# A change to a kernel

A Trainium2 kernel in raw Bass. Each change is traced through the code before it is run; then its result is given, and at the end why.

## The inputs

From the reference program:

~~~python
kernel_name = 'mk_xattn_ffn_d2_seqx_r4_5add20'
~~~

The reference program's inputs, by name, type and shape:

~~~text
x: float32 [4, 512, 256]
ctx_1024: float32 [4, 512, 256]
L0_xattn_W_diff: float32 [256, 256]
L0_xattn_b_diff: float32 [256]
L0_xattn_ln_g: float32 [256]
L0_xattn_ln_b: float32 [256]
L0_xattn_W1: float32 [1024, 256]
L0_xattn_b1: float32 [1024]
L0_xattn_W2: float32 [256, 1024]
L0_xattn_b2: float32 [256]
L0_ffn_W_in: float32 [256, 256]
L0_ffn_b_in: float32 [256]
L0_ffn_W_gate: float32 [256, 8]
L0_ffn_b_gate: float32 [8]
L0_ffn_W1: float32 [8, 256, 1024]
L0_ffn_b1: float32 [8, 1024]
L0_ffn_W2: float32 [8, 1024, 256]
L0_ffn_b2: float32 [8, 256]
L0_ffn_W_out: float32 [256, 256]
L0_ffn_b_out: float32 [256]
L1_xattn_Wq: float32 [256, 256]
L1_xattn_bq: float32 [256]
L1_xattn_Wk: float32 [256, 256]
L1_xattn_bk: float32 [256]
L1_xattn_Wv: float32 [256, 256]
L1_xattn_bv: float32 [256]
L1_xattn_Wo: float32 [256, 256]
L1_xattn_bo: float32 [256]
L1_ffn_w_red: float32 [256, 16]
L1_ffn_wg: float32 [8, 16]
L1_ffn_W1: float32 [8, 256, 512]
L1_ffn_b1: float32 [8, 512]
L1_ffn_W2: float32 [8, 512, 256]
L1_ffn_b2: float32 [8, 256]
~~~

## The kernel

This version passes the check below. Parts that the changes do not touch are left out, as marked.

~~~python
import numpy as np
import concourse.bass as bass
from concourse import mybir
from contextlib import ExitStack
F32 = mybir.dt.float32
F32R = mybir.dt.float32r
F16 = mybir.dt.float16
I32 = mybir.dt.int32
U32 = mybir.dt.uint32
ALU = mybir.AluOpType
ACT = mybir.ActivationFunctionType
AX = mybir.AxisListType
NB, TB, P, D = 4, 4, 128, 256
NT = NB * TB
S = 512
E = 8
TOK = 256
SUB = TOK // P
N0 = (2 * NT * P + E * (TOK - 1)) // TOK
N1 = (NT * P + E * (TOK - 1)) // TOK
H0, H1 = 1024, 512
NH, HD = 16, 16
WS = 64.0
VS = 64.0
LNES = float(np.log(1024.0))
class Queue:
    def __init__(self, sem):
        self.sem, self.n, self.items = sem, 0, []
    def __call__(self, fn, *waits, inc=True):
        self.items.append((fn, flat(waits), inc))
        if inc:
            self.n += 1
            return (self.sem, self.n)
        return None
    def last(self):
        return (self.sem, self.n)
    def play(self, eng):
        seen = {}
        for fn, waits, inc in self.items:
            for sem, value in waits:
                if value > seen.get(sem.name, 0):
                    eng.wait_ge(sem, value)
                    seen[sem.name] = value
            made = fn(eng)
            if inc:
                made.then_inc(self.sem, 1)
def flat(waits):
    out = []
    for w in waits:
        if w is None:
            continue
        if isinstance(w, list):
            out += flat(w)
        else:
            out.append(w)
    return out
class Buf:
    def __init__(self, ap, rel=None):
        self.ap, self.rel = ap[(slice(None),) * len(ap.shape)], rel or []
class Ring:
    def __init__(self, aps):
        self.bufs, self.at = [Buf(a) for a in aps], 0
    def take(self):
        b = self.bufs[self.at % len(self.bufs)]
        self.at += 1
        return b
def build(nc, a, out, stop=4):
    ctx = ExitStack()
    with ctx:
        base = [nc.sbuf_base + (-nc.sbuf_base) % 64]
        names = [0]
        def at(off, shape, dt=F32):
            names[0] += 1
            return nc.alloc_sbuf_tensor_at(f"t{names[0]}", shape, dt, offset=off)
        def size(shape, dt):
            n = 2 if dt == F16 else 4
            for s in shape[1:]:
                n *= s
            return n + (-n) % 32
        class Zone:
            def __init__(self, start, length):
                self.start, self.end, self.at = start, start + length, start
            def __call__(self, *shape, dt=F32):
                t = at(self.at, list(shape), dt)
                self.at += size(shape, dt)
                assert self.at <= self.end, (shape, self.at - self.end)
                return t
            def reset(self):
                self.at = self.start
        class Zones:
            def __init__(self, *zones):
                self.zones = zones
            def __call__(self, *shape, dt=F32):
                n = size(shape, dt)
                for z in self.zones:
                    if z.at + n <= z.end:
                        return z(*shape, dt=dt)
                raise AssertionError(("no room", shape, [z.end - z.at for z in self.zones]))
        def sem(name):
            return ctx.enter_context(nc.semaphore(name))
        K = 1024
        b0 = base[0]
        PZ = Zone(b0, 40 * K)
        WA = Zone(PZ.end, 20 * K)
        SZ = Zone(WA.end, 19 * K)
        MZ = Zone(SZ.end, 128 * K)
        assert MZ.end <= nc.sbuf_usable_end, (MZ.end, nc.sbuf_usable_end)
        T = Queue(sem("s_pe"))
        V = Queue(sem("s_dve"))
        A = Queue(sem("s_act"))
        G = Queue(sem("s_pool"))
        Y = Queue(None)
        chans = {}
        def dma(q, name, o, i, *waits):
            if name not in chans:
                chans[name] = [sem("d_" + name), 0]
            c = chans[name]
            c[1] += 16
            s, v = c[0], c[1]
            q(lambda e: e.dma_start(o, i).then_inc(s, 16), *waits, inc=False)
            return (s, v)
        def everyone():
            return [T.last(), V.last(), A.last(), G.last()] + [(c[0], c[1]) for c in chans.values()]
        PB = [ctx.enter_context(nc.psum_tensor(f"pb{i}", [128, 1024], F32)) for i in range(4)]
        def banks(ids):
            return Ring([PB[i // 2][:, i % 2 * 512:i % 2 * 512 + 512] for i in ids])
        def pairs(ids):
            return Ring([PB[i][:, :] for i in ids])
        def held(rings, toks):
            for r in rings:
                for b in r.bufs:
                    b.rel = toks
        X = PZ(128, NT, D)
# ... lines 134 to 148 left out
        U = PZ(128, 128)
# ... lines 150 to 161 left out
        def bcast(n):
            return a[n].partition_broadcast(128)
        def loads_a():
            dma(Y, "wa", WdT[:, :, :], a["WdT"])
            dma(Y, "wa", W1T[:, :, :], a["W1T"])
            dma(Y, "wa", W2T[:, :, :], a["W2T"])
            dma(Y, "wa", pp[:, :], a["pp"])
            for i, n in enumerate(["L0_xattn_ln_g", "L0_xattn_ln_b", "L0_xattn_b_diff", "L0_xattn_b2", "L0_ffn_b_out",
                                   "L1_xattn_bo", "L1_xattn_bv"]):
                t = dma(Y, "wa", bc[:, i, :], bcast(n))
            return t
        def loads_b():
            dma(Y, "wb", Win[:, :, :], a["Win"])
            dma(Y, "wb", bin_[:, :], bcast("L0_ffn_b_in"))
            dma(Y, "wb", Wg[:, :, :], a["Wg"])
            dma(Y, "wb", bgate[:, :], bcast("L0_ffn_b_gate"))
            dma(Y, "wb", U[:, :], a["U"])
            dma(Y, "wb", io8[:, :], a["io8"])
            dma(Y, "wb", ioj[:, :], a["ioj"])
            dma(Y, "wb", Wout[:, :, :], a["Wout"])
            return dma(Y, "wb", b1m[:, :], a["b1m0"])
        t_oneset = V(lambda e: e.memset(ones[:, :], 1.0))
        t_idh = V(lambda e: e.tensor_copy(identh[:, :], ident[:, :]), ld["ident"])
        def vts(o, i, s1, s2, o0, o1, *w):
            return V(lambda e: e.tensor_scalar(o, i, s1, s2, o0, o1), *w)
        def vtt(o, x, y, op, *w, q=None):
            return (q or V)(lambda e: e.tensor_tensor(o, x, y, op), *w)
        def vstt(o, x, s, y, o0, o1, *w):
            return V(lambda e: e.scalar_tensor_tensor(out=o, in0=x, scalar=s, in1=y, op0=o0, op1=o1), *w)
        def vcopy(o, i, *w):
            return V(lambda e: e.tensor_copy(o, i), *w)
        def act(o, i, f, *w, bias=0.0, scale=1.0, accum=None):
            if accum is None:
                return A(lambda e: e.activation(o, i, f, bias=bias, scale=scale), *w)
            return A(lambda e: e.activation(o, i, f, bias=bias, scale=scale, accum_out=accum), *w)
        def acopy(o, i, *w):
            return act(o, i, ACT.Copy, *w)
        def mm(o, l, r, st, sp, *w, inc=False, skip=False):
            return T(lambda e: e.matmul(o, l, r, start=st, stop=sp, skip_group_check=skip), *w, inc=inc)
        def tr(o, i, idn, *w, inc=False):
            return T(lambda e: e.transpose(o, i, idn), *w, inc=inc)
        smalls = []
        def rsqrt(v, n, tmp, *w, parts=128):
            y, i1, t1, hv = (tmp[0:parts, k * n:(k + 1) * n] for k in range(4))
            c = V(lambda e: e.tensor_single_scalar(i1.bitcast(I32), v.bitcast(I32), 1, ALU.logical_shift_right), *w)
            vts(hv, v, -0.5, None, ALU.mult, ALU.bypass)
            c = V(lambda e: e.tensor_scalar(y.bitcast(I32), i1.bitcast(I32), -1.0, float(0x5f3759df), ALU.mult, ALU.add), c)
            for _ in range(4):
                c = vtt(t1, y, hv, ALU.mult, c)
                c = vtt(t1, t1, y, ALU.mult, c)
                c = vstt(y, t1, 1.5, y, ALU.add, ALU.mult, c)
            return y, c
        def ln_stats(tiles, zone, *w):
            n = len(tiles)
            st, mv, ve, tmp = zone(128, n, 6), zone(128, n, 2), zone(128, n), zone(128, 4 * n)
            for i, t in enumerate(tiles):
                wi = w[0][i] if isinstance(w[0], list) and len(w[0]) == n and len(w) == 1 else list(w)
                s = V(lambda e, i=i, t=t: e.bn_stats(st[:, i, :], t), wi)
            for i in range(n):
                g = V(lambda e, i=i: e.bn_aggr(mv[:, i, :], st[:, i, :]), s)
            c = vts(ve[:, :], mv[:, :, 1], 1e-5, None, ALU.add, ALU.bypass, g)
            y, c = rsqrt(ve[:, :], n, tmp[:, :], c)
            return [(mv[:, i, 0:1], y[:, i:i + 1]) for i in range(n)], c
        def weave(*gens):
            gens = [g for g in gens if g is not None]
            while gens:
                for g in list(gens):
                    if next(g, gens) is gens:
                        gens.remove(g)
        def beside(main, side, rate):
            due = 0.0
            for _ in main:
                due += rate
                while due >= 1:
                    due -= 1
                    next(side, None)
            weave(side)
        def chain(*gens):
            for g in gens:
                yield from g
        def keep(g, box):
            box += (yield from g)
# ... lines 244 to 246 left out
        LNZ = Zone(SZ.start, 8 * K)
        CT = [Buf(MZ(128, 4, D + 1)) for _ in range(2)]
        Q = [Buf(MZ(128, 4, D)) for _ in range(2)]
        TQ, TC, LQ, LC = (Buf(MZ(128, 4, D)) for _ in range(4))
        DT = [Buf(MZ(128, 2, S)) for _ in range(2)]
        LT = [Buf(MZ(128, 2, S)) for _ in range(2)]
        ET = [Buf(MZ(128, 4, S)) for _ in range(2)]
        UB = Ring([MZ(128, D)[:, :] for _ in range(2)])
        UT = Ring([MZ(128, 2, 128)[:, :, :] for _ in range(2)])
        HT = [Buf(MZ(128, 2, S)) for _ in range(2)]
        gt_at = MZ.at
        GT = Ring([MZ(128, S)[:, :] for _ in range(16)])
        XB = [Buf(MZ(128, 4, D))]
# ... lines 260 to 262 left out
        def transpose4(ring, tiles, evac, *w):
            k = ring.take()
            for i, t in enumerate(tiles):
                tok = tr(k.ap[:, i * 128:(i + 1) * 128], t, ident[:, :], k.rel, ld["ident"], *w, inc=i == len(tiles) - 1)
            tok = evac(k.ap, tok)
            k.rel = [tok]
            return tok
# ... lines 270 to 305 left out
        def s_exp(b):
            s = st[b]
            for mc in range(4):
                k = bS.take()
                for c in range(2):
                    tok = mm(k.ap, LT[b % 2].ap[:, c, mc * 128:(mc + 1) * 128], DT[b % 2].ap[:, c, :], c == 0, c == 1,
                             s["e"], k.rel, inc=c == 1)
                te = act(ET[b % 2].ap[:, mc, :], k.ap, ACT.Exp, tok, ET[b % 2].rel, scale=-1.0 / 16)
                k.rel = [te]
            DT[b % 2].rel = LT[b % 2].rel = [tok]
            s["te"] = te
# ... lines 317 to 401 left out
        UZ = [Buf(MZ(128, 4, D)) for _ in range(1)] * 2
        kd = nc.dram_tensor("kd", (NB, 2, 128, 2, S), F32, kind="Internal").ap()
        qd = nc.dram_tensor("qd", (NB, 2, 128, 2, S), F32, kind="Internal").ap()
        md = nc.dram_tensor("md", (NB, NH, S), F32, kind="Internal").ap()
        vd = nc.dram_tensor("vd", (NB, 128, 4, NH, 64), F16, kind="Internal").ap()
        tkd, tvd = {}, {}
        def project(ring, hl, src, wi, bi, c, *w):
            k = ring.take()
            for kk in range(2):
                tok = mm(k.ap, Wqkv[:, wi, kk, c * 128:(c + 1) * 128], src[:, kk, :], kk == 0, kk == 1, *w, k.rel, t_wc,
                         inc=kk == 1)
            hi = hl.ap[:, 0, c, :]
            th = act(hi, k.ap, ACT.Identity, tok, hl.rel, t_wa, bias=pp[:, bi + c:bi + c + 1])
            tl = vstt(hl.ap[:, 1, c, :], k.ap, pp[:, bi + c:bi + c + 1], hi.bitcast(F32), ALU.add, ALU.subtract, th, hl.rel)
            k.rel = [tl]
            return th, tl
        def kv(b):
            ct = KVC.take()
            tct = dma(Y, f"ctt{b % 2}", ct.ap, a["ctxT"][b], ct.rel)
# ... lines 421 to 441 left out
        KVC = Ring([gz(128, 2, S) for _ in range(2)])
        KHL = Buf(gz(128, 2, 2, S, dt=F32R))
        VAB = Buf(gz(128, 4, NH, 64, dt=F16))
        VF = Ring([gz(128, D) for _ in range(2)])
# ... lines 446 to 456 left out
        def finish():
            ov = out.rearrange("b (t p) d -> p (b t) d", p=128)
            t = dma(Y, "out", ov, X[:, :, :], everyone())
            Y(lambda e: e.wait_ge(*t), inc=False)
        def emit():
            block = ctx.enter_context(nc.Block())
            @block.sync
            def _(eng):
                Y.play(eng)
            @block.gpsimd
            def _(eng):
                G.play(eng)
            @block.scalar
            def _(eng):
                A.play(eng)
            @block.vector
            def _(eng):
                V.play(eng)
            @block.tensor
            def _(eng):
                T.play(eng)
# ... lines 478 to 481 left out
        bar = everyone()
        buf0 = nc.dram_tensor("buf0", (N0 * TOK, 2 * D), F16, kind="Internal").ap()
        obuf0 = nc.dram_tensor("obuf0", (N0 * TOK, D), F32, kind="Internal").ap()
        def zero_rows(buf, n, zone, *w):
            zt = zone(128, 2 * D, dt=F16)
            tz = V(lambda e: e.memset(zt[:, :], 0.0), *w)
            return dma(Y, buf.tensor.name, buf.rearrange("(j p) d -> p j d", p=128),
                       zt[:, :].unsqueeze(1).to_broadcast([128, n * SUB, 2 * D]), tz)
        class Weights:
            def __init__(self, zone, e1, e2):
                self.w1h, self.w1l = zone(128, e1, dt=F16), zone(128, e1, dt=F16)
                self.w2h, self.w2l = zone(128, e2, dt=F16), zone(128, e2, dt=F16)
                self.t1, self.t2 = [], []
        CH = 1024
        def split_weights(src, hi, lo, n, ring, tag, *w):
            toks = []
            for i in range(n // CH):
                s = ring.take()
                r = slice(i * CH, (i + 1) * CH)
                td = dma(Y, f"{tag}{ring.at % len(ring.bufs)}", s.ap, src[:, r], s.rel, *w)
                th = act(hi[:, r], s.ap, ACT.Copy, td, *w, scale=WS)
                tl = vstt(lo[:, r], s.ap, WS, hi[:, r], ALU.mult, ALU.subtract, th, td)
                s.rel = [tl]
                toks = [tl]
                yield
            return toks
        def routing(ns, idx, nt_max, zone, *w):
            O = [zone(128, NT, E) for _ in range(ns)]
            M = O[0] if ns == 1 else zone(128, NT, E)
            C = [zone(128, NT, E) for _ in range(2)]
# ... lines 512 to 527 left out
            for i, sh in enumerate((1, 2, 4, 8)):
                nx = C[i % 2]
                vcopy(nx[:, 0:sh, :], cur[:, 0:sh, :], c)
                c = vtt(nx[:, sh:, :], cur[:, sh:, :], cur[:, 0:NT - sh, :], ALU.add, c)
                cur = nx
            V(lambda e: e.tensor_scalar(smi[:, :].bitcast(I32), cur[:, NT - 1, :], float(TOK - 1), None, ALU.add, ALU.bypass), c)
            c = V.last()
            c = V(lambda e: e.tensor_single_scalar(smi[:, :].bitcast(I32), smi[:, :].bitcast(I32), 8, ALU.logical_shift_right), c)
            c = vcopy(sm[:, 0, :], smi[:, :].bitcast(I32), c)
            p = 0
            for i, sh in enumerate((1, 2, 4)):
                vcopy(sm[:, i + 1, 0:sh], sm[:, p, 0:sh], c)
                c = vtt(sm[:, i + 1, sh:], sm[:, p, sh:], sm[:, p, 0:E - sh], ALU.add, c)
                p = i + 1
            vtt(sm[:, 4, :], sm[:, 3, :], sm[:, 0, :], ALU.subtract, c)
            ce = vtt(cmp[:, :, :], sm[0:1, 3, :].unsqueeze(1).to_broadcast([1, nt_max, E]),
                     ioj[0:1, 0:nt_max].unsqueeze(2).to_broadcast([1, nt_max, E]), ALU.is_le, c)
            ce = V(lambda e: e.tensor_reduce(tef[:, :], cmp[:, :, :], AX.X, ALU.add), ce)
            return O, M, C, cur, tot, tmp, sm, k1, ce, tef, tei, pf, pi, c
        def positions(ns, r, hc):
# ... lines 548 to 551 left out
            te = vts(tei[2][:, :].bitcast(I32), tef[:, :], float(E - 1), float(D), ALU.min, ALU.mult, ce)
            c = vtt(tmp[:, :, :], cur[:, :, :], tot[:, :, :], ALU.subtract, c)
            c = vtt(tmp[:, :, :], k1.ap[:, 0:128].rearrange("p (t e) -> p t e", e=E), tmp[:, :, :], ALU.add, c)
            k1.rel = [c]
            c = vstt(tmp[:, :, :], sm[:, 4, :].unsqueeze(1).to_broadcast([128, NT, E]), float(TOK), tmp[:, :, :],
                     ALU.mult, ALU.add, c)
            for s in range(ns):
                o = C[s % 2]
                c2 = vtt(o[:, :, :], O[s][:, :, :], tmp[:, :, :], ALU.mult, c)
                c2 = V(lambda e, s=s, o=o: e.tensor_reduce(pf[:, s, :], o[:, :, :], AX.X, ALU.add), c2)
                c2 = vcopy(pi[:, s, :].bitcast(U32), pf[:, s, :], c2)
            return pi, tei, te, c2
        def scatter(buf, rows, pi, ns, tag, *w):
            for t in range(NT):
                for s in range(ns):
                    name = tag
                    chans.setdefault(name, [sem("d_" + name) if name not in chans else chans[name][0], 0])
                    ch = chans[name]
                    ch[1] += 16
                    G(lambda e, t=t, s=s, ch=ch: e.indirect_dma_start(
                        out=buf, out_offset=bass.IndirectOffsetOnAxis(ap=pi[:, s, t:t + 1].bitcast(U32), axis=0),
                        in_=rows[:, t, :], in_offset=None).then_inc(ch[0], 16), *w, inc=False)
            return (ch[0], ch[1])
        def experts(zone, buf, obuf, n, HC, W, func, b1m, b2m, tei, tag, *w):
# ... lines 576 to 587 left out
            regs = {}
            def reg(q, key, src, top):
                def go(e):
                    regs[key] = e.value_load(src, min_val=0, max_val=top)
                q(go, *w, inc=False)
            def load(j):
# ... lines 594 to 602 left out
                xx = xt.take()
                ev = vcopy(xx.ap, kh, tok, xx.rel)
                k.rel = [ev]
                return xx, ev
            nxt = load(0)
            tout = None
            for j in range(n):
                xx, ev = nxt
# ... lines 611 to 614 left out
                for g in range(HC // 2):
# ... lines 616 to 627 left out
                    for h2 in range(2):
                        hc = 2 * g + h2
                        ta = A(lambda e, m=m, k=k, h2=h2, hc=hc, j=j: e.activation(
                            m.ap[:, h2, :], k.ap[:, h2 * TOK:(h2 + 1) * TOK], func,
                            bias=b1m[:, bass.ds(regs["a", j] + hc, 1)], scale=1.0 / WS), tok, m.rel)
                    k.rel = [ta]
                    h, l = mh.take(), ml.take()
                    th = vcopy(h.ap, m.ap, ta, h.rel)
                    tl = vtt(l.ap, m.ap, h.ap, ALU.subtract, th, l.rel)
                    m.rel = [tl]
                    mids.append((h, l, tl))
# ... lines 639 to 642 left out
                for s in range(SUB):
                    k = bD.take()
                    i, last = 0, HC * 3 - 1
                    for hc in range(HC):
                        h, l, tl = mids[hc // 2]
                        for src, ww in ((h, W.w2h), (l, W.w2h), (h, W.w2l)):
                            tok = T(lambda e, k=k, src=src, hc=hc, s=s, ww=ww, i=i, j=j, last=last: e.matmul(
                                k.ap[:, 0:D], src.ap[:, hc % 2, s * 128:(s + 1) * 128],
                                ww[:, bass.ds(regs["t", j] + hc * D, D)], start=i == 0, stop=i == last),
                                tl, k.rel, W.t2, inc=i == last)
                            i += 1
                    tv = V(lambda e, o2=o2, k=k, s=s, j=j: e.scalar_tensor_tensor(
# ... lines 655 to 660 left out
                o2.rel = [to]
                tout = ([tout] if tout else []) + [to] if j >= n - 2 else None
            return [t for t in flat(tout)]
        def gather(obuf, pi, s, t, dst, name, *w):
            chans.setdefault(name, [sem("d_" + name) if name not in chans else chans[name][0], 0])
            ch = chans[name]
            ch[1] += 16
            G(lambda e: e.indirect_dma_start(
                out=dst, out_offset=None, in_=obuf,
                in_offset=bass.IndirectOffsetOnAxis(ap=pi[:, s, t:t + 1].bitcast(U32), axis=0)).then_inc(ch[0], 16),
                *w, inc=False)
            return (ch[0], ch[1])
# ... lines 673 to 675 left out
        LNZ = Zone(SZ.start, 19 * K)
        HLz = Zone(WA.start, 20 * K)
        HL = HLz(128, NT, 2 * D, dt=F16)
        b2m0 = LNZ(128, E * D)
        SRZ = Zone(LNZ.at, 8 * K)
        SR = Ring([LNZ(128, CH)[:, :] for _ in range(2)])
        tr0 = Zone(MZ.start + 96 * K, 32 * K)
        XN, XT_, HF, HT_ = (Buf(tr0(128, 4, D), bar) for _ in range(4))
# ... lines 684 to 695 left out
        def moe_pre(b):
            sc, tk = ln_stats([X[:, 4 * b + t, :] for t in range(4)], lnz2, bar)
            for t in range(4):
                c = vts(XN.ap[:, t, :], X[:, 4 * b + t, :], *sc[t], ALU.subtract, ALU.mult, tk, XN.rel)
            yield
            xt4 = XT_.ap[:, :, :].rearrange("p a n -> p (a n)").rearrange("p (c n) -> p c n", c=2)
            for c2 in range(2):
                ev = transpose4(bT, [XN.ap[:, t, c2 * 128:(c2 + 1) * 128] for t in range(4)],
                                lambda k, tok: acopy(xt4[:, c2, :], k, tok, XT_.rel), c)
            XN.rel = [T.last()]
            yield
            for t in range(4):
                k = bY.take()
                for c2 in range(2):
                    tok = mm(k.ap[:, 0:D], xt4[:, c2, t * 128:(t + 1) * 128], Win[:, c2, :], c2 == 0, c2 == 1, ev, t_wb,
                             k.rel, inc=c2 == 1)
                th = vtt(HF.ap[:, t, :], k.ap[:, 0:D], bin_[:, :], ALU.add, tok, HF.rel)
                k.rel = [th]
            XT_.rel = [tok]
            yield
            hs = HL[:, 4 * b:4 * b + 4, :]
            tc_ = acopy(hs[:, :, 0:D], HF.ap[:, :, :], th)
            tl = vtt(hs[:, :, D:2 * D], HF.ap[:, :, :], hs[:, :, 0:D], ALU.subtract, tc_)
            ht4 = HT_.ap[:, :, :].rearrange("p a n -> p (a n)").rearrange("p (c n) -> p c n", c=2)
            for c2 in range(2):
                ev = transpose4(bT, [HF.ap[:, t, c2 * 128:(c2 + 1) * 128] for t in range(4)],
                                lambda k, tok: acopy(ht4[:, c2, :], k, tok, HT_.rel), th)
            HF.rel = [T.last(), tl]
            yield
            k = bY.take()
            for t in range(4):
                for c2 in range(2):
                    tok = mm(k.ap[:, t * E:(t + 1) * E], ht4[:, c2, t * 128:(t + 1) * 128], Wg[:, c2, :], c2 == 0, c2 == 1,
                             ev, t_wb, k.rel, inc=c2 == 1)
            HT_.rel = [tok]
            lg = lgz[:, 4 * b:4 * b + 4, :]
            c = vtt(lg, k.ap[:, 0:4 * E].rearrange("p (t e) -> p t e", e=E), bgate[:, :].unsqueeze(1).to_broadcast([128, 4, E]),
                    ALU.add, tok)
            k.rel = [c]
            for t in range(4):
                tt = 4 * b + t
                cm = V(lambda e, tt=tt: e.max(top[:, tt, :], lgz[:, tt, :]), c)
            for t in range(4):
                tt = 4 * b + t
# ... lines 740 to 742 left out
        sp1 = keep(split_weights(a["w1m0"], W0.w1h, W0.w1l, E * 2 * H0, SR, "wm", bar), W0.t1)
        weave(chain(*[moe_pre(b) for b in range(NB)]), sp1)
        cis, hls = [st[b]["i"] for b in range(NB)], [st[b]["hl"] for b in range(NB)]
        c = vcopy(idxf[:, :, :], idxu[:, :, 0:2].bitcast(U32).rearrange("p t s -> p s t"), cis)
        d01 = LNZ(128, NT)
        c1 = vtt(d01[:, :], top[:, :, 1], top[:, :, 0], ALU.subtract, cis)
        c1 = act(d01[:, :], d01[:, :], ACT.Exp, c1)
        c1 = vts(ww[:, 2, :], d01[:, :], 1.0, None, ALU.add, ALU.bypass, c1)
        c1 = V(lambda e: e.reciprocal(ww[:, 0, :], ww[:, 2, :]), c1)
        tw = vtt(ww[:, 1, :], d01[:, :], ww[:, 0, :], ALU.mult, c1)
# ... lines 753 to 759 left out
        tsc = scatter(buf0, HL, pi0, 2, "sc0", tpos, hls, tzero0)
        weave(keep(split_weights(a["w2m0"], W0.w2h, W0.w2l, E * 2 * H0, SR, "wm", [tpos, te0, tw, tzero0]), W0.t2))
        SRZ.reset()
        ez = Zones(Zone(WA.start, 20 * K), Zone(LNZ.at, LNZ.end - LNZ.at), SRZ)
        te0 = experts(ez, buf0, obuf0, N0, 8, W0, ACT.Relu, b1m, b2m0, tei0, "e0", tsc, te0, tb2, t_wb, W0.t2)
        bar = everyone()
        MZ.reset()
        cz = Zone(MZ.start, 128 * K)
        GB = Ring([cz(128, 2, D)[:, :, :] for _ in range(4)])
        MO = [cz(128, 4, D) for _ in range(2)]
        MT = [Buf(cz(128, 2, S)) for _ in range(2)]
# ... lines 771 to 774 left out
        def combine(b):
            mo, mt = MO[b % 2], MT[b % 2]
            txo = vtt(X[:, 4 * b:4 * b + 4, :], X[:, 4 * b:4 * b + 4, :], bout.unsqueeze(1).to_broadcast([128, 4, D]),
                      ALU.add, bar, q=G)
            gs = []
# ... lines 780 to 785 left out
            for t in range(4):
                tt = 4 * b + t
                g, tg = gs[t]
                c = vts(mo[:, t, :], g.ap[:, 0, :], ww[:, 0, tt:tt + 1], None, ALU.mult, ALU.bypass, tg, tw, bar, st[b].get("mo"))
                c = vstt(mo[:, t, :], g.ap[:, 1, :], ww[:, 1, tt:tt + 1], mo[:, t, :], ALU.mult, ALU.add, c)
                g.rel = [c]
            for c2 in range(2):
                ev = transpose4(bT, [mo[:, t, c2 * 128:(c2 + 1) * 128] for t in range(4)],
                                lambda k, tok: acopy(mt.ap[:, c2, :], k, tok, mt.rel), c)
            st[(b + 2)] = dict(st.get(b + 2, {}), mo=T.last())
            for t in range(4):
                k = bY.take()
                for c2 in range(2):
                    tok = mm(k.ap[:, 0:D], mt.ap[:, c2, t * 128:(t + 1) * 128], Wout[:, c2, :], c2 == 0, c2 == 1, ev, k.rel,
                             t_wb, inc=c2 == 1)
                tx2 = vtt(X[:, 4 * b + t, :], k.ap[:, 0:D], X[:, 4 * b + t, :], ALU.add, tok, txo)
                k.rel = [tx2]
            mt.rel = [tok]
            return tx2
        x2 = [combine(b) for b in range(NB)]
        if stop == 2:
            finish()
            emit()
            return
        def qprep(b, *w):
            s = st3[b]
            sc, tk = ln_stats([X[:, 4 * b + t, :] for t in range(4)], AZ, *w)
            for t in range(4):
                c = vts(XN_.ap[:, t, :], X[:, 4 * b + t, :], *sc[t], ALU.subtract, ALU.mult, tk, XN_.rel)
            yield
            xt = XTR.take()
            for c2 in range(2):
                ev = transpose4(bX, [XN_.ap[:, t, c2 * 128:(c2 + 1) * 128] for t in range(4)],
                                lambda k, tok, c2=c2: vcopy(xt.ap[:, c2, :], k, tok, xt.rel), c)
                yield
            XN_.rel = [T.last()]
            s["txb"] = vtt(X[:, 4 * b:4 * b + 4, :], X[:, 4 * b:4 * b + 4, :], bo.unsqueeze(1).to_broadcast([128, 4, D]),
                           ALU.add, c, t_wa, q=G)
            for c2 in range(2):
                th, tl = project(bX, QHL, xt.ap, 0, 12, c2, ev)
                yield
            xt.rel = [T.last()]
            s["qd"] = dma(Y, f"qw{b % 2}", qd[b].rearrange("q p c n -> p q c n"), QHL.ap.bitcast(F32), th, tl)
            QHL.rel = [s["qd"]]
            yield
        def load_qk(b, which):
            s = st3[b]
            if which == "q":
                dv = QS[b % 2][:, :, :].bitcast(F32)
                src, order, tok, rel = qd[b], (0, 0, 1), s["qd"], qrel[b % 2]
            else:
                dv = KS[b % 2][:, :, :].bitcast(F32).rearrange("p (s j) n -> p j s n", j=2)
                src, order, tok, rel = kd[b], (0, 1, 0), tkd[b], krel[b % 2]
            sv = src.rearrange("q (j r b) c n -> j q r (b c) n", j=2, r=16)
            for j in range(2):
                for g in range(3):
                    r0 = 64 * j + 16 * g
                    d = dv[r0:r0 + 16] if which == "q" else dv[r0:r0 + 16, j]
                    t = dma(Y, f"{which}s{b % 2}", d, sv[j, order[g]], tok, rel)
            if which == "q":
                for j in range(2):
                    t = dma(Y, f"qs{b % 2}", QS[b % 2][64 * j + 48:64 * j + 49, :, :].bitcast(F32),
                            MT_.ap[32:33, :].bitcast(F32).unsqueeze(1).to_broadcast([1, 8, S]), tz, rel)
            s[which] = t
        def load_v(b):
            st3[b]["v"] = dma(Y, f"va{b % 2}", VA[b % 2].ap, vd[b], tvd[b], VA[b % 2].rel)
        def maxima(b):
            s, mx = st3[b], MXB[b % 2]
            for t in range(4):
                for h in range(NH):
                    k = bM.take()
                    tok = mm(k.ap, QS[b % 2][:, h // 2, t * 128:(t + 1) * 128], KS[b % 2][:, h, :],
                             True, True, s["q"], s["k"], k.rel, inc=True)
                    tm = V(lambda e, t=t, h=h, k=k: e.tensor_reduce(mx[:, t, h:h + 1], k.ap, AX.X, ALU.max), tok)
                    k.rel = [tm]
                    yield
            k = bX.take()
            for t in range(4):
                tt = tr(k.ap[0:16, t * 128:(t + 1) * 128], mx[:, t, :], ident[:, :], tm, k.rel, inc=t == 3)
            te = vts(MT_.ap[0:16, :], k.ap[0:16, :], -1.0, None, ALU.mult, ALU.bypass, tt, MT_.rel)
            k.rel = [te]
            tm = MT_.rel = [dma(Y, "md", md[b], MT_.ap[0:16, :].bitcast(F32), te)]
            for j in range(2):
                tq = dma(Y, f"qs{b % 2}", QS[b % 2][64 * j + 48:64 * j + 49, :, :].bitcast(F32),
                         md[b].rearrange("(s j) n -> j s n", j=2)[j:j + 1], tm, tok)
            s["m"] = tq
            yield
        LAG = 2
        def attend(b):
            s, va = st3[b], VA[b % 2]
            cxv = CX.ap.rearrange("p a n -> p (a n)").rearrange("p (t h d) -> p t h d", t=4, h=NH)
            pend, late = [], []
            def av(ko, j, h, kp, eh, el, th, tl):
                for i in range(2):
                    kc = 2 * kp + i
                    for e_, te in ((eh, th), (el, tl)):
                        tok = mm(ko.ap[64 * j:64 * j + 64, :], va.ap[:, kc, h, :], e_.ap[:, i, :], kc == 0 and e_ is eh,
                                 kc == 3 and e_ is el, te, s["v"], ko.rel, inc=i == 1)
                        e_.rel = [tok]
                if j == 1 and kp == 1:
                    o = OS.take()
                    ev = vcopy(o.ap, ko.ap, tok, o.rel)
                    ko.rel = [ev]
                    late.append((h // 2, o, ev))
            def norm(g, o, ev):
                k, rc = bX.take(), RC.take()
                for t in range(4):
                    tok = tr(k.ap[:, t * 128:(t + 1) * 128], o.ap[:, t * 128:(t + 1) * 128], ident[:, :], ev, k.rel, inc=t == 3)
                o.rel = [tok]
                kv = k.ap.rearrange("p (t j x) -> p t j x", t=4, j=2)
                c = V(lambda e: e.reciprocal(rc.ap[:, :, :, 0], kv[:, :, :, 16]), tok)
                dst = cxv[:, :, 2 * g:2 * g + 2, :]
                c1 = vtt(dst, kv[:, :, :, 0:16], rc.ap.to_broadcast([128, 4, 2, 16]), ALU.mult, c, CX.rel)
                tm = RD.take()
                c2 = vtt(tm.ap, kv[:, :, :, 32:48], rc.ap.to_broadcast([128, 4, 2, 16]), ALU.mult, c)
                k.rel = [c2]
                return vtt(dst, dst, tm.ap, ALU.add, c1, c2)
            n = 0
            for h in range(NH):
                if h % 2 == 0:
                    ko = bO.take()
                for kp in range(2):
                    k = bS.take()
                    for i in range(2):
                        kc = 2 * kp + i
                        tok = mm(k.ap[:, i * S:(i + 1) * S], KS[b % 2][:, h, kc * 128:(kc + 1) * 128],
                                 QS[b % 2][:, h // 2, :], True, True, s["m"], s["k"], k.rel, inc=i == 1)
                    e32, eh, el = E32.take(), EH.take(), EL.take()
                    kv = k.ap.rearrange("p (i n) -> p i n", i=2)
                    t32 = act(e32.ap, kv, ACT.Exp, tok, e32.rel, t_ln, scale=0.25, bias=ebias[:, 0:1])
                    th = act(eh.ap, kv, ACT.Exp, tok, eh.rel, scale=0.25, bias=ebias[:, 0:1])
                    k.rel = [th]
                    tl = vtt(el.ap, e32.ap, eh.ap, ALU.subtract, th, t32, el.rel, q=V if n % 4 == 3 else G)
                    e32.rel = [tl]
                    if late:
                        norm(*late.pop())
                    yield
                    pend.append((ko, h % 2, h, kp, eh, el, th, tl))
                    if len(pend) > LAG:
                        av(*pend.pop(0))
                    n += 1
                    yield
            qrel[b % 2] = krel[b % 2] = [T.last(), tok]
            while pend:
                av(*pend.pop(0))
            va.rel = [T.last()]
            yield
            while late:
                tx_ = norm(*late.pop())
            cx = CX.ap.rearrange("p a n -> p (a n)").rearrange("p (t d) -> p t d", t=4)
            ct = XTR.take()
            for c2 in range(2):
                ev = transpose4(bX, [cx[:, t, c2 * 128:(c2 + 1) * 128] for t in range(4)],
                                lambda k, tok: acopy(ct.ap[:, c2, :], k, tok, ct.rel), tx_)
            CX.rel = [T.last()]
            yield
            for t in range(4):
                k = bX.take()
                for c2 in range(2):
                    tok = mm(k.ap[:, 0:D], ct.ap[:, c2, t * 128:(t + 1) * 128], Wqkv[:, 3, c2, :], c2 == 0, c2 == 1, ev, t_wc,
                             k.rel, inc=c2 == 1)
                tx2 = vtt(X[:, 4 * b + t, :], k.ap[:, 0:D], X[:, 4 * b + t, :], ALU.add, tok, s["txb"])
                k.rel = [tx2]
                if t % 2:
                    yield
            ct.rel = [tok]
            s["x"] = tx2
        bar = everyone()
        MZ.reset()
        QS = [MZ(128, 8, S, dt=F32R) for _ in range(2)]
        KS = [MZ(128, NH, S, dt=F32R) for _ in range(2)]
        VA = [Buf(MZ(128, 4, NH, 64, dt=F16), bar) for _ in range(2)]
        AZ = Zones(Zone(WA.start, 20 * K), Zone(SZ.start, 19 * K), MZ)
        E32 = Ring([AZ(128, 2, S) for _ in range(2)])
        EH = Ring([AZ(128, 2, S, dt=F16) for _ in range(LAG + 2)])
        EL = Ring([AZ(128, 2, S, dt=F16) for _ in range(LAG + 2)])
        QHL = Buf(AZ(128, 2, 2, S, dt=F32R), bar)
        XN_, CX = Buf(AZ(128, 4, D), bar), Buf(AZ(128, 4, D), bar)
        XTR = Ring([AZ(128, 2, S) for _ in range(2)])
        MT_ = Buf(AZ(128, S, dt=F32R), bar)
        MXB = [AZ(128, 4, NH) for _ in range(2)]
        RC, RD = Ring([AZ(128, 4, 2, 1) for _ in range(2)]), Ring([AZ(128, 4, 2, 16) for _ in range(2)])
        ebias = AZ(128, 1)
        OS = Ring([at(Win_off, [128, S]), at(Wout_off, [128, S])])
        held((E32, EH, EL, XTR, OS, RC, RD), bar)
        krel, qrel = [None, None], [None, None]
        tz = V(lambda e: e.memset(MT_.ap[32:33, :].bitcast(F32), 0.0), bar)
        t1row = V(lambda e: e.memset(MT_.ap[64:65, :].bitcast(F32), 1.0), bar)
        t_ln = V(lambda e: e.memset(ebias[:, :], LNES), bar)
        for i in range(2):
            qrel[i] = [G(lambda e, i=i: e.memset(QS[i][:, :, :].bitcast(F32), 0.0), bar)]
            t0 = (V if i == 0 else G)(lambda e, i=i: e.memset(KS[i][:, :, :].bitcast(F32), 0.0), bar)
            for j in range(2):
                t0_ = dma(Y, f"one{i}", KS[i][64 * j + 48:64 * j + 49, :, :].bitcast(F32).rearrange(
                    "o (p j) n -> o p j n", j=2)[:, :, j, :],
                    MT_.ap[64:65, :].bitcast(F32).unsqueeze(1).to_broadcast([1, 8, S]), t0, t1row)
            krel[i] = [t0_]
        bX, bO, bM, bS = banks([0]), banks([1]), banks([2, 3]), pairs([2, 3])
        held((bX, bM, bS, bO), bar)
        st3 = {b: {} for b in range(NB)}
        for b in range(2):
            load_qk(b, "k")
            load_v(b)
        weave(qprep(0, bar))
        load_qk(0, "q")
        weave(chain(qprep(1, bar)), maxima(0))
        for b in range(NB):
            if b + 1 < NB:
                load_qk(b + 1, "q")
            if 1 <= b < NB - 1:
                load_qk(b + 1, "k")
                load_v(b + 1)
            beside(attend(b), chain(qprep(b + 2, bar) if b + 2 < NB else iter(()), maxima(b + 1) if b + 1 < NB else iter(())), 1.15)
        if stop == 3:
            finish()
            emit()
            return
        bar = everyone()
        MZ.reset()
        buf1 = nc.dram_tensor("buf1", (N1 * TOK, 2 * D), F16, kind="Internal").ap()
        obuf1 = nc.dram_tensor("obuf1", (N1 * TOK, D), F32, kind="Internal").ap()
        W1 = Weights(MZ, E * 2 * H1, E * 2 * H1)
        HL = MZ(128, NT, 2 * D, dt=F16)
        XN = [Buf(MZ(128, 4, D), bar) for _ in range(2)]
        XT_ = [Buf(MZ(128, 2, S), bar) for _ in range(2)]
        rz = Zone(MZ.at, MZ.end - MZ.at)
        SRZ = Zone(WA.start, 20 * K)
        SR = Ring([SRZ(128, CH) for _ in range(4)])
        LNZ = Zone(SZ.start, 19 * K)
        b2m1 = LNZ(128, E * D)
        b1m1 = LNZ(128, 32)
        wgT, xrT, wgt = LNZ(16, E), [Buf(rz(16, S), bar) for _ in range(2)], LNZ(E, 64)
        lgz1, top1, idxu1, idxf1, exz, scr = rz(128, NT, E), rz(128, NT, 8), rz(128, NT, 8), rz(128, 1, NT), rz(128, NT, E), LNZ(128, NT)
        dma(Y, "wd", b2m1[:, :], a["L1_ffn_b2"].rearrange("e d -> (e d)").partition_broadcast(128), bar)
        dma(Y, "wd", b1m1[:, :], a["b1m1"], bar)
        dma(Y, "wd", wred[:, :, :], a["wred"], bar)
        t_wd = dma(Y, "wd", wg8[:, :], a["L1_ffn_wg"], bar)
        tzero1 = zero_rows(buf1, N1, rz, bar)
        bT, bS, bY = banks([0, 1]), banks([2, 3, 4]), banks([5, 6, 7])
        held((bT, bS, bY), bar)
        c = V(lambda e: e.tensor_tensor(wgt[:, 0:16], wg8[:, :], wg8[:, :], ALU.mult), t_wd, bar)
        c = V(lambda e: e.tensor_reduce(wgt[:, 16:17], wgt[:, 0:16], AX.X, ALU.add), c)
        y, c = rsqrt(wgt[:, 16:17], 1, wgt[:, 20:24], c, parts=E)
        c = vtt(wgt[:, 17:18], wgt[:, 16:17], y, ALU.mult, c)
        c = vts(wgt[:, 17:18], wgt[:, 17:18], 1e-4, None, ALU.max, ALU.bypass, c)
        c = V(lambda e: e.reciprocal(wgt[:, 18:19], wgt[:, 17:18]), c)
        c = vts(wgt[:, 32:48], wg8[:, :], wgt[:, 18:19], None, ALU.mult, ALU.bypass, c)
        k = bY.take()
        tok = tr(k.ap[0:16, 0:E], wgt[:, 32:48], ident[0:E, 0:E], c, k.rel, inc=True)
        t_wg = vcopy(wgT[:, :], k.ap[0:16, 0:E], tok)
        k.rel = [t_wg]
        def gate(b):
            xn, xt, xr = XN[b % 2], XT_[b % 2], xrT[b % 2]
            sc, tk = ln_stats([X[:, 4 * b + t, :] for t in range(4)], LNZ, bar)
            for t in range(4):
                c = vts(xn.ap[:, t, :], X[:, 4 * b + t, :], *sc[t], ALU.subtract, ALU.mult, tk, xn.rel)
            yield
            hs = HL[:, 4 * b:4 * b + 4, :]
            tc_ = acopy(hs[:, :, 0:D], xn.ap, c)
            tl = vtt(hs[:, :, D:2 * D], xn.ap, hs[:, :, 0:D], ALU.subtract, tc_)
            for c2 in range(2):
                ev = transpose4(bT, [xn.ap[:, t, c2 * 128:(c2 + 1) * 128] for t in range(4)],
                                lambda k, tok: acopy(xt.ap[:, c2, :], k, tok, xt.rel), c)
            xn.rel = [T.last(), tl]
            yield
            k = bY.take()
            for c2 in range(2):
                tok = mm(k.ap[0:16, :], wred[:, c2, :], xt.ap[:, c2, :], c2 == 0, c2 == 1, ev, t_wd, k.rel, inc=c2 == 1)
            xt.rel = [tok]
            ex = acopy(xr.ap, k.ap[0:16, :], tok, xr.rel)
            k.rel = [ex]
            k = bY.take()
            for t in range(4):
                tok = mm(k.ap[:, t * E:(t + 1) * E], xr.ap[:, t * 128:(t + 1) * 128], wgT[:, :], True, True, ex, t_wg, k.rel, inc=t == 3)
            xr.rel = [tok]
            c = vcopy(lgz1[:, 4 * b:4 * b + 4, :], k.ap[:, 0:4 * E].rearrange("p (t e) -> p t e", e=E), tok)
            k.rel = [c]
            for t in range(4):
                tt = 4 * b + t
                cm = V(lambda e, tt=tt: e.max(top1[:, tt, :], lgz1[:, tt, :]), c)
            for t in range(4):
                tt = 4 * b + t
                ci = V(lambda e, tt=tt: e.max_index(idxu1[:, tt, :].bitcast(U32), top1[:, tt, :], lgz1[:, tt, :]), cm)
            st[b]["i"], st[b]["hl"] = ci, tl
            yield
        weave(chain(*[gate(b) for b in range(NB)]),
              chain(keep(split_weights(a["w1m1"], W1.w1h, W1.w1l, E * 2 * H1, SR, "wn", bar), W1.t1),
                    keep(split_weights(a["w2m1"], W1.w2h, W1.w2l, E * 2 * H1, SR, "wn", bar), W1.t2)))
        cis, hls = [st[b]["i"] for b in range(NB)], [st[b]["hl"] for b in range(NB)]
        c = vcopy(idxf1[:, :, :], idxu1[:, :, 0:1].bitcast(U32).rearrange("p t s -> p s t"), cis)
        c1 = vtt(exz[:, :, :], lgz1[:, :, :], top1[:, :, 0:1].to_broadcast([128, NT, E]), ALU.subtract, cis)
        c1 = act(exz[:, :, :], exz[:, :, :], ACT.Exp, c1)
        c1 = V(lambda e: e.tensor_reduce(scr[:, :], exz[:, :, :], AX.X, ALU.add), c1)
        tsc1 = V(lambda e: e.reciprocal(scr[:, :], scr[:, :]), c1)
        rr = list(routing(1, idxf1, N1, rz, c, t_wb))
# ... lines 1081 to 1085 left out
        GB = Ring([SRZ0(128, D) for SRZ0 in [Zone(WA.start, 20 * K)] for _ in range(8)])
# ... lines 1087 to 1096 left out
def layouts(v):
    f = np.float32
    c = np.ascontiguousarray
    def kmaj(w, k):
        return c(w.reshape(k, 128, w.shape[-1]).transpose(1, 0, 2))
    def heads(w):
        return w.reshape(-1, 4, 2, 2, 16).transpose(0, 2, 3, 4, 1).reshape(w.shape)
# ... lines 1104 to 1126 left out
    d["w2m0"] = c(v["L0_ffn_W2"].reshape(8, 8, 128, D).transpose(2, 0, 1, 3).reshape(128, -1))
    d["ctxT"] = c(v["ctx_1024"].reshape(NB, S, 2, 128).transpose(0, 3, 2, 1))
    d["Wqkv"] = c(np.stack([kmaj(w, 2) for w in (heads(v["L1_xattn_Wq"]), heads(v["L1_xattn_Wk"]), v["L1_xattn_Wv"],
                                                  v["L1_xattn_Wo"])], 1))
# ... lines 1131 to 1137 left out
def kernel(**inputs):
    import concourse.bacc as bacc
    from concourse.bass_utils import run_bass_kernel_spmd
    arrays = layouts({n: np.asarray(x) for n, x in inputs.items()})
    nc = bacc.Bacc("TRN2", target_bir_lowering=False, num_devices=1)
    aps = {n: nc.dram_tensor("in_" + n, x.shape, mybir.dt.from_np(x.dtype), kind="ExternalInput").ap()
           for n, x in arrays.items()}
    out = nc.dram_tensor("out_0", (NB, S, D), F32, kind="ExternalOutput").ap()
    build(nc, aps, out)
    r = run_bass_kernel_spmd(nc, [{"in_" + n: x for n, x in arrays.items()}], core_ids=[0])
    return r.results[0]["out_0"]
~~~

## The check

Each version is built for the chip and then run in the instruction-level simulator with its race detector on. The run must end, and the outputs must be finite and agree with the reference within bounds. A version can fail by a data race, a semaphore race, a deadlock, NaN or inf, wrong values, a read of memory that it has not written, or a refusal by the build. The simulator fills memory that was never written with NaN and refuses most reads of bytes that still belong to an earlier tile. The race detector takes semaphore waits and drains, with what follows from them, as order. Queue order serves between TensorE's matmuls and transposes, except in the row-tile case below; on another engine it does not order a compute instruction's write after an earlier compute instruction's read, whatever the distance. It also counts as data races, when nothing orders them, two engines on one PSUM bank and 32-partition quadrant, reads included; two matmuls from different row tiles of one tiling mode into one bank and quadrant; and two Pool instructions in which different Q7 cores both read or both write the same 16 partitions, the cores being counted from each operand's start partition. A wait on an engine's compute instruction covers its earlier compute instructions. Most reads of SBUF or PSUM bytes last written under another tensor's name are refused, padding included.

## Change 1, to the kernel above

~~~diff
--- before.py
+++ after.py
@@ -828,37 +828,39 @@
             s["qd"] = dma(Y, f"qw{b % 2}", qd[b].rearrange("q p c n -> p q c n"), QHL.ap.bitcast(F32), th, tl)
             QHL.rel = [s["qd"]]
             yield
-        def load_qk(b, which):
-            s = st3[b]
+        def load_qk(b, which, half):
+            s, sl = st3[b], slice(4 * half, 4 * half + 4)
             if which == "q":
                 dv = QS[b % 2][:, :, :].bitcast(F32)
-                src, order, tok, rel = qd[b], (0, 0, 1), s["qd"], qrel[b % 2]
+                src, order, tok, rel = qd[b], (0, 0, 1), s["qd"], qrel[b % 2, half]
             else:
                 dv = KS[b % 2][:, :, :].bitcast(F32).rearrange("p (s j) n -> p j s n", j=2)
-                src, order, tok, rel = kd[b], (0, 1, 0), tkd[b], krel[b % 2]
+                src, order, tok, rel = kd[b], (0, 1, 0), tkd[b], krel[b % 2, half]
             sv = src.rearrange("q (j r b) c n -> j q r (b c) n", j=2, r=16)
             for j in range(2):
                 for g in range(3):
                     r0 = 64 * j + 16 * g
-                    d = dv[r0:r0 + 16] if which == "q" else dv[r0:r0 + 16, j]
-                    t = dma(Y, f"{which}s{b % 2}", d, sv[j, order[g]], tok, rel)
+                    d = dv[r0:r0 + 16, sl] if which == "q" else dv[r0:r0 + 16, j, sl]
+                    t = dma(Y, f"{which}s{b % 2}{half}", d, sv[j, order[g]][:, sl], tok, rel)
             if which == "q":
                 for j in range(2):
-                    t = dma(Y, f"qs{b % 2}", QS[b % 2][64 * j + 48:64 * j + 49, :, :].bitcast(F32),
-                            MT_.ap[32:33, :].bitcast(F32).unsqueeze(1).to_broadcast([1, 8, S]), tz, rel)
-            s[which] = t
+                    t = dma(Y, f"qs{b % 2}{half}", QS[b % 2][64 * j + 48:64 * j + 49, sl, :].bitcast(F32),
+                            MT_.ap[32:33, :].bitcast(F32).unsqueeze(1).to_broadcast([1, 4, S]), tz, rel)
+            s[which, half] = t
         def load_v(b):
             st3[b]["v"] = dma(Y, f"va{b % 2}", VA[b % 2].ap, vd[b], tvd[b], VA[b % 2].rel)
+            yield
         def maxima(b):
             s, mx = st3[b], MXB[b % 2]
-            for t in range(4):
-                for h in range(NH):
-                    k = bM.take()
-                    tok = mm(k.ap, QS[b % 2][:, h // 2, t * 128:(t + 1) * 128], KS[b % 2][:, h, :],
-                             True, True, s["q"], s["k"], k.rel, inc=True)
-                    tm = V(lambda e, t=t, h=h, k=k: e.tensor_reduce(mx[:, t, h:h + 1], k.ap, AX.X, ALU.max), tok)
-                    k.rel = [tm]
-                    yield
+            for half in range(2):
+                for t in range(4):
+                    for h in range(8 * half, 8 * half + 8):
+                        k = bM.take()
+                        tok = mm(k.ap, QS[b % 2][:, h // 2, t * 128:(t + 1) * 128], KS[b % 2][:, h, :],
+                                 True, True, s["q", half], s["k", half], k.rel, inc=True)
+                        tm = V(lambda e, t=t, h=h, k=k: e.tensor_reduce(mx[:, t, h:h + 1], k.ap, AX.X, ALU.max), tok)
+                        k.rel = [tm]
+                        yield
             k = bX.take()
             for t in range(4):
                 tt = tr(k.ap[0:16, t * 128:(t + 1) * 128], mx[:, t, :], ident[:, :], tm, k.rel, inc=t == 3)
@@ -866,12 +868,12 @@
             k.rel = [te]
             tm = MT_.rel = [dma(Y, "md", md[b], MT_.ap[0:16, :].bitcast(F32), te)]
             for j in range(2):
-                tq = dma(Y, f"qs{b % 2}", QS[b % 2][64 * j + 48:64 * j + 49, :, :].bitcast(F32),
+                tq = dma(Y, f"qm{b % 2}", QS[b % 2][64 * j + 48:64 * j + 49, :, :].bitcast(F32),
                          md[b].rearrange("(s j) n -> j s n", j=2)[j:j + 1], tm, tok)
             s["m"] = tq
             yield
         LAG = 2
-        def attend(b):
+        def attend(b, share):
             s, va = st3[b], VA[b % 2]
             cxv = CX.ap.rearrange("p a n -> p (a n)").rearrange("p (t h d) -> p t h d", t=4, h=NH)
             pend, late = [], []
@@ -909,29 +911,38 @@
                     for i in range(2):
                         kc = 2 * kp + i
                         tok = mm(k.ap[:, i * S:(i + 1) * S], KS[b % 2][:, h, kc * 128:(kc + 1) * 128],
-                                 QS[b % 2][:, h // 2, :], True, True, s["m"], s["k"], k.rel, inc=i == 1)
+                                 QS[b % 2][:, h // 2, :], True, True, s["m"], k.rel, inc=i == 1)
                     e32, eh, el = E32.take(), EH.take(), EL.take()
                     kv = k.ap.rearrange("p (i n) -> p i n", i=2)
                     t32 = act(e32.ap, kv, ACT.Exp, tok, e32.rel, t_ln, scale=0.25, bias=ebias[:, 0:1])
-                    th = act(eh.ap, kv, ACT.Exp, tok, eh.rel, scale=0.25, bias=ebias[:, 0:1])
-                    k.rel = [th]
-                    tl = vtt(el.ap, e32.ap, eh.ap, ALU.subtract, th, t32, el.rel, q=V if n % 4 == 3 else G)
+                    if n % 8 in share[0]:
+                        th = vcopy(eh.ap, e32.ap, t32, eh.rel)
+                        k.rel = [t32]
+                    else:
+                        th = act(eh.ap, kv, ACT.Exp, tok, eh.rel, scale=0.25, bias=ebias[:, 0:1])
+                        k.rel = [th]
+                    tl = vtt(el.ap, e32.ap, eh.ap, ALU.subtract, th, t32, el.rel, q=V if n % 8 in share[1] else G)
                     e32.rel = [tl]
-                    if late:
-                        norm(*late.pop())
                     yield
                     pend.append((ko, h % 2, h, kp, eh, el, th, tl))
                     if len(pend) > LAG:
                         av(*pend.pop(0))
+                    if late:
+                        norm(*late.pop())
                     n += 1
                     yield
-            qrel[b % 2] = krel[b % 2] = [T.last(), tok]
+                if h % 8 == 7:
+                    qrel[b % 2, h // 8] = krel[b % 2, h // 8] = [tok]
+            s["tail"] = tail(b, pend, late, av, norm)
+        def tail(b, pend, late, av, norm):
+            s = st3[b]
             while pend:
                 av(*pend.pop(0))
-            va.rel = [T.last()]
+            VA[b % 2].rel = [T.last()]
             yield
             while late:
                 tx_ = norm(*late.pop())
+            yield
             cx = CX.ap.rearrange("p a n -> p (a n)").rearrange("p (t d) -> p t d", t=4)
             ct = XTR.take()
             for c2 in range(2):
@@ -968,34 +979,46 @@
         ebias = AZ(128, 1)
         OS = Ring([at(Win_off, [128, S]), at(Wout_off, [128, S])])
         held((E32, EH, EL, XTR, OS, RC, RD), bar)
-        krel, qrel = [None, None], [None, None]
+        krel, qrel = {}, {}
         tz = V(lambda e: e.memset(MT_.ap[32:33, :].bitcast(F32), 0.0), bar)
         t1row = V(lambda e: e.memset(MT_.ap[64:65, :].bitcast(F32), 1.0), bar)
         t_ln = V(lambda e: e.memset(ebias[:, :], LNES), bar)
         for i in range(2):
-            qrel[i] = [G(lambda e, i=i: e.memset(QS[i][:, :, :].bitcast(F32), 0.0), bar)]
+            qrel[i, 0] = qrel[i, 1] = [G(lambda e, i=i: e.memset(QS[i][:, :, :].bitcast(F32), 0.0), bar)]
             t0 = (V if i == 0 else G)(lambda e, i=i: e.memset(KS[i][:, :, :].bitcast(F32), 0.0), bar)
             for j in range(2):
                 t0_ = dma(Y, f"one{i}", KS[i][64 * j + 48:64 * j + 49, :, :].bitcast(F32).rearrange(
                     "o (p j) n -> o p j n", j=2)[:, :, j, :],
                     MT_.ap[64:65, :].bitcast(F32).unsqueeze(1).to_broadcast([1, 8, S]), t0, t1row)
-            krel[i] = [t0_]
+            krel[i, 0] = krel[i, 1] = [t0_]
         bX, bO, bM, bS = banks([0]), banks([1]), banks([2, 3]), pairs([2, 3])
         held((bX, bM, bS, bO), bar)
         st3 = {b: {} for b in range(NB)}
+        nothing = lambda: iter(())
+        def load_half(b, half):
+            load_qk(b, "q", half)
+            load_qk(b, "k", half)
+        def load_later(b):
+            load_half(b, 0)
+            yield
         for b in range(2):
-            load_qk(b, "k")
-            load_v(b)
+            for half in range(2):
+                load_qk(b, "k", half)
+            weave(load_v(b))
         weave(qprep(0, bar))
-        load_qk(0, "q")
+        for half in range(2):
+            load_qk(0, "q", half)
         weave(chain(qprep(1, bar)), maxima(0))
+        load_qk(1, "q", 0)
         for b in range(NB):
-            if b + 1 < NB:
-                load_qk(b + 1, "q")
-            if 1 <= b < NB - 1:
-                load_qk(b + 1, "k")
-                load_v(b + 1)
-            beside(attend(b), chain(qprep(b + 2, bar) if b + 2 < NB else iter(()), maxima(b + 1) if b + 1 < NB else iter(())), 1.15)
+            if b == 0:
+                load_qk(1, "q", 1)
+            elif b + 1 < NB:
+                load_half(b + 1, 1)
+            beside(attend(b, ((0, 4), (2,)) if b + 1 < NB else ((0, 2, 4, 6), (1, 5))),
+                   chain(st3[b - 1]["tail"] if b else nothing(), load_v(b + 1) if 1 <= b < NB - 1 else nothing(), qprep(b + 2, bar) if b + 2 < NB else nothing(),
+                         maxima(b + 1) if b + 1 < NB else nothing(), load_later(b + 2) if b + 2 < NB else nothing()), 1.25)
+        weave(st3[NB - 1]["tail"])
         if stop == 3:
             finish()
             emit()
~~~

### Trace

1. Hunks in order.
- `load_qk` gains `half`: slices `sl` = 0:4 or 4:8 of the head-pair dim of QS/KS, semaphores `qs{b%2}{half}` and `ks{b%2}{half}`, `qrel`/`krel` keyed by (slot, half).
- `load_v` becomes a generator.
- `maxima` loops half, t, h; the max row DMA moves to semaphore `qm{b%2}`.
- `attend` drops the `s["k"]` wait, makes `eh` by `vcopy` on some steps, moves `norm` after `av`, releases QS/KS per half, and hands its end to `tail`.
- `tail` holds the last `av`s, `norm`, the CX transposes and the Wo matmuls.
- The driver puts `tail(b-1)`, `load_v`, `qprep`, `maxima`, `load_later` beside `attend(b)` at rate 1.25.
- No SBUF or PSUM allocation changes; six semaphore names are added.

2. Shapes. `sv[j, order[g]]` is [16, 8, 512]; `[:, sl]` gives [16, 4, 512], equal to `dv[r0:r0+16, sl]` and `dv[r0:r0+16, j, sl]`. The zero row is [1, 4, 512] on both sides. Heads 8·half..8·half+7 use pairs `h // 2` = 4·half..4·half+3, which is `sl`. Shapes agree.

3. Emission timing. `attend` yields 64 times (yield 2n+1 after the exp of step n, 2n+2 after its av/norm). After yield y the side has run floor(1.25·y) steps: 1, 2, 3, 5, 6, 7, 8, 10, ... 80. `tail` has 5 yields plus the closing lines, `load_v` 1, `qprep` 6, `maxima` 65, `load_later` 1.
- b=0: qprep(2) steps 1-6, maxima(1) 7-71, load_later(2) step 72 at yield 58.
- b=1: tail 1-5, load_v 6, qprep 7-12, maxima 13-77, load_later(3) step 78 at yield 63.
- b=2: tail 1-5, load_v 6, maxima 7-71.

4. Half releases. `load_later(b+2)` reads `qrel[b%2, 0]`, set after h=7 (yield 32). Yields 58 and 63 are later, so the token is the last S matmul of h=7. `load_half(b+1, 1)` is emitted after `attend(b-1)` ended, so it has the h=15 token. The `qm` DMA covers all 8 pairs and waits `tok`, the last maxima matmul, which follows waits on both halves. The dropped `s["k"]` wait is covered on TensorE by the earlier `s["k", half]` waits in `maxima`, and `s["m"]` follows from them. Each `qs`/`ks` semaphore is reused only after a `rel` token that follows the wait on its previous full count. Closed.

5. Bank 1 (`bO`, one buffer, so `ko` is the same object throughout). In attend(1), `ko = bO.take()` has no effect on memory. tail(0) step 1 emits av for steps 30 and 31 after yield 1 and sets `ko.rel = [ev]`. The first av of attend(1) comes at n=2 and reads that `ko.rel`. Ordered.

6. EH/EL rings, 4 deep, 32 takes per batch. Step n=0 takes slot 0 (av of step 28, emitted at n=30); n=2 takes slot 2, whose av(30) was emitted at side step 1. `e_.rel` is current. `th = vcopy(eh.ap, e32.ap, t32, eh.rel)` is SBUF f32 to f16 on VectorE; `tl` waits `th` and `t32`, and `e32.rel = [tl]` covers the copy's read. `k.rel = [t32]` is the only PSUM reader on those steps. Sound.

7. VA. `load_v(b+1)` at side step 6 reads `VA[(b-1)%2].rel`, set in tail step 1 to `T.last()`; the final av matmuls have i=1 and increment. Closed by that line.

8. CX, one buffer for all batches. tail(0) step 3 (after yield 3) emits the transposes and sets `CX.rel = [T.last()]`. The first `norm` of attend(1) needs av of step 3, at n=5, yield 12. `c1` there waits `CX.rel`. Write after read is ordered. The transposes wait `tx_`, the last VectorE add of norm g=7, covering earlier ones. Is `late` non-empty in tail? In-loop avs reach step 29, so g=6 (step 27) is normed at n=29, and g=7 is appended by av(31) in tail. `tx_` is defined.

9. OS, RC, RD rings of 2. `norm` now runs at once after `av`: `o.rel` is set before reuse two groups later. `rc` and `tm` have no `rel`. `c = V(reciprocal(rc...), tok)` overwrites rc read by c1, c2 of norm g-2 on VectorE. Chain: `tok` transposes wait `k.rel` on bank 0, which descends from c2 of norm g-1 or later users of bank 0, themselves waiting on it; a wait on c2(g-1) covers earlier VectorE work. `c2` writes `tm.ap`, read by the add of norm g-2; `c2` waits `c`, which follows `tok`, which follows c2(g-1), later on the queue than add(g-2). Closed for both.

10. Bank 0 (`bX`) is shared by norm, tail, qprep and maxima's end. Each user takes `k`, and sets `k.rel` before the next yield: `transpose4`, `project`, `norm`, the Wo loop, and the maxima end all do so within one step. No interleave falls between take and release.

11. XTR ring of 2. Take order: qprep0 s0, qprep1 s1, qprep2 s0, tail0 s1, qprep3 s0, tail1 s1, tail2 s0, tail3 s1. `ct.rel = [tok]` of tail(0) runs at side step 6, before tail(1). qprep's `xt.rel` is set before its last yield. In each case the previous holder's release is recorded before the next write is emitted.

12. X. tail(b) writes X[4b+t] after `s["txb"]`; qprep(b+2) touches other tiles. `weave(st3[3]["tail"])` precedes `everyone()`. Fine.

13. MXB and MT_. maxima(b+1) overwrites `mx` read by transposes of maxima(b-1): `tm` waits a later TensorE `tok`, covering them. `MT_.rel` is the md DMA. `md` waits are per b on one semaphore, each issued after `te`, which waits the previous one.

14. Deadlock? Every token waited on is created before its waiter in emission order, and each queue plays in emission order, so no cycle forms. maxima(1) is created in the b=0 call after both `load_qk(1,"q",·)`; `s["q",0]` for b=2 is set at step 72 of b=0 and half 1 before attend(1). Keys exist. `load_half(3,0)` at step 78 needs `st3[3]["qd"]` from step 12. The qd read waits `qw` at its own count: `qw0` for b=2 follows `QHL.rel` chains, so a single DMA is in flight.

15. PSUM overlap. `bM` is banks 2, 3 = PB[1]; `bS` is PB[2], PB[3] = banks 4-7. Disjoint. Semaphore count grows by six against the 256 on the core, of which some are reserved; the full list of names lies in lines left out.

16. Weighing. No fault was found. The riskiest new access is the early reload of half 0 of QS/KS while attend(b) still reads half 1 of the same tensor; the byte ranges are disjoint and `qrel[b % 2, h // 8] = krel[b % 2, h // 8] = [tok]` orders it after h=7. Next is the deferred tail against CX, closed by `CX.rel`. Values are unchanged up to the f16 rounding of `eh`, compensated by `el`. A pass is expected.

Verdict before the run: it passes the check (chance of passing: 85 in 100).

### Result

The version passed the check.

## Why change 1 passed

A near version failed with a data race:

~~~text
RaceCondition: Single-core race (core 0)
WRITE(t214_262) without proper synchronization with prior op READ(t214_262) which is PE instruction #3464, but this WRITE is only synchronized with PE instructions through #3462. The current op is SDMA packets on HWDGE queue of SP (qSPDynamicHW) engines 0,1,2,3,4,5,6,7,8,9,10,11,12,13,14,15 (#221 on engine 0).
Prior Instruction I-17257 :  PE Matmult wait:S[s_pool]>=52 out=[dt.float32@pb0_set+512:[[1024, 64], [1, 512]]] in=[dt.float16@t223_271_set:[[1024, 128], [1, 512]], dt.float16@t214_262_set+2944:[[4096, 128], [1, 64]]] start_tensor_calc=False stop_tensor_calc=False tile_size=(128, 64) tile_position=(0, 0) 
[cut]
~~~

From that version to this one:

~~~diff
--- before.py
+++ after.py
@@ -850,4 +850,5 @@
         def load_v(b):
             st3[b]["v"] = dma(Y, f"va{b % 2}", VA[b % 2].ap, vd[b], tvd[b], VA[b % 2].rel)
+            yield
         def maxima(b):
             s, mx = st3[b], MXB[b % 2]
@@ -1004,5 +1005,5 @@
             for half in range(2):
                 load_qk(b, "k", half)
-            load_v(b)
+            weave(load_v(b))
         weave(qprep(0, bar))
         for half in range(2):
@@ -1015,7 +1016,6 @@
             elif b + 1 < NB:
                 load_half(b + 1, 1)
-                load_v(b + 1)
             beside(attend(b, ((0, 4), (2,)) if b + 1 < NB else ((0, 2, 4, 6), (1, 5))),
-                   chain(st3[b - 1]["tail"] if b else nothing(), qprep(b + 2, bar) if b + 2 < NB else nothing(),
+                   chain(st3[b - 1]["tail"] if b else nothing(), load_v(b + 1) if 1 <= b < NB - 1 else nothing(), qprep(b + 2, bar) if b + 2 < NB else nothing(),
                          maxima(b + 1) if b + 1 < NB else nothing(), load_later(b + 2) if b + 2 < NB else nothing()), 1.25)
         weave(st3[NB - 1]["tail"])
~~~

The weakest place is the reload of `VA[b % 2]`. The change moves the release `VA[b % 2].rel = [T.last()]` out of `attend` into `tail`, which runs beside the next batch (for the last batch, after the loop). By the code, `dma` waits on whatever `.rel` holds at the moment of emission, so `load_v(b + 1)` must be emitted after that line. The `chain` does it: `st3[b - 1]["tail"]` sets the release at side step 1, and `load_v(b + 1)` follows at step 6.

The near version called `load_v(b + 1)` before `beside`, where the kernel above had it. There the call was safe because `attend` set `va.rel` itself. With the tail deferred, the release was stale, and the sync queue was likely ordered only by the h=15 token that `load_half(b + 1, 1)` waits on: PE #3462 in the message.

The racing read, #3464, fits `av` of step 29: offset 2944 = 2·1024 + 14·64 gives kc=2, h=14, writing bank 1 (`pb0_set+512`). It is emitted after the last score matmul, so that token does not cover it. The pair is likely `load_v(2)` against batch 0.

The Trainium skill, "DMA: Bandwidth & Descriptors", states that DMA engines do not wait on semaphores; only the issuing sequencer does. The overwrite could therefore also happen on a chip (not run).

The trace in hindsight. Step 7 decided it: `load_v(b+1)` at side step 6 reads the release set in tail step 1, the very order the near version lacked. Step 3's counts support it and recompute correctly (step 72 at yield 58, step 78 at yield 63).

Step 9 has two slips that leave its conclusion standing. `rc` and `tm` do hold a `rel`, set to `bar` by `held`, though `norm` never waits on it or updates it. In `tail` a `yield` lies between the last `av` and its `norm`, so there `norm` does not run at once.

Step 16 ranked the half reload of QS/KS and then CX as riskiest and left out VA, the place where the near version broke. Step 15's semaphore total rested on left-out lines; the build accepted the net six more, which settles that doubt. The agreement with the reference also settles, in the simulator, the `vcopy` form of `eh`.

To carry over. When the end of a stage is deferred into a generator that runs beside the next batch, list every `.rel` assignment that moved with it. Check that each reload of those buffers is emitted after the assignment, since the token is read at emission.
